# A change to a kernel

A Trainium2 kernel in raw Bass. Each change is traced through the code before it is run; then its result is given, and at the end why.

## The inputs

From the reference program:

~~~python
kernel_name = 'mk_xattn_ffn_d1_seqx_r8_5ac541'
~~~

The reference program's inputs, by name, type and shape:

~~~text
x: float32 [8, 56, 256]
ctx_2048: float32 [8, 1500, 256]
mask_BxSx4224_bf0: bool [8, 56, 528]
L0_xattn_wq: float32 [256, 256]
L0_xattn_wk: float32 [256, 256]
L0_xattn_wv: float32 [256, 256]
L0_xattn_wo: float32 [256, 256]
L0_ffn_router_w: float32 [8, 256]
L0_ffn_gate_w: float32 [8, 512, 256]
L0_ffn_up_w: float32 [8, 512, 256]
L0_ffn_down_w: float32 [8, 256, 512]
~~~

## The kernel

This version passes the check below.

~~~python
from contextlib import ExitStack
import numpy as np
import concourse.bass as bass
from concourse import mybir
F32 = mybir.dt.float32
F32R = mybir.dt.float32r
I32 = mybir.dt.int32
ALU = mybir.AluOpType
ACT = mybir.ActivationFunctionType
AXX = mybir.AxisListType.X
P = 128
B, SQ, D = 8, 56, 256
KV = 1500
E, I = 8, 512
HALF = P // 2
PAIRS = B // 2
KD = D // P
CH = 12
CP = KV // CH
SB = 3
SC = KV // SB
GC = CH // SB
BANK = 512
TOK = B * SQ
PT = 2 * SQ
IC = I // P
UNITS = E * IC
CCOLS = (2 * KD + KD) * P
WCOLS = IC * CCOLS
TSLOTS, NSLOTS = 3, 4
LO_DVE = 2 * IC
HT = TOK // 2
SCALE = 1.0 / 16.0
EPS = 1e-5
TOP_P = 0.9
MASKED = -3.0e38
WARM = 22
IDENT_STEPS, CONSTS = 2, 10
def build(nc, x, wproj, rw, ctx_t, ctx_n, wffn, out):
    with ExitStack() as ctx:
        def sb(name, shape, dt=F32):
            return ctx.enter_context(nc.sbuf_tensor(name, shape, dt))
        def pb(name, cols):
            return ctx.enter_context(nc.psum_tensor(name, [P, cols], F32))
        def sem(name):
            return ctx.enter_context(nc.semaphore(name))
        scores = pb("scores", SB * BANK)
        tail = pb("tail", BANK)
        ptb = [pb(f"ptb{i}", BANK) for i in range(2)]
        ob = pb("ob", BANK)
        mb = pb("mb", BANK)
        gate_ps = [scores[:, 0:TOK], scores[:, 2 * BANK:2 * BANK + TOK]]
        up_ps = [scores[:, BANK:BANK + TOK], ob[:, 0:TOK]]
        y_ps = [ptb[0][:, 0:TOK], ptb[1][:, 0:TOK]]
        gate_bank = [ptb[0][:, 0:TOK] if u == 2 else gate_ps[u % 2] for u in range(UNITS)]
        up_bank = [ptb[1][:, 0:TOK] if u == 2 else up_ps[u % 2] for u in range(UNITS)]
        wb_ps = tail[:, 0:TOK]
        pt_banks = [ptb[0][:, :], ptb[1][:, :], scores[:, 2 * BANK:3 * BANK], scores[:, BANK:2 * BANK]]
        x2T_cols = tail[:, P:3 * P].rearrange("p (k t) -> p k t", k=KD)
        xnT_banks = [ptb, [scores[:, 2 * BANK:3 * BANK], tail]]
        q_banks = [[ob, mb], ptb]
        k_banks = [ob, mb]
        v_banks = ptb
        logit_cols = tail[:, 3 * P:3 * P + E]
        ring = [sb(f"ring{i}", [P, WCOLS]) for i in range(TSLOTS)]
        rows = [sb(f"rows{i}", [P, CH * D]) for i in range(NSLOTS)]
        whi = [sb(f"whi{i}", [P, WCOLS], F32R) for i in range(2)]
        wlo = [sb(f"wlo{i}", [P, WCOLS], F32R) for i in range(2)]
        x0 = sb("x0", [P, PAIRS, D])
        x1 = sb("x1", [P, PAIRS, D])
        xn = sb("xn", [P, PAIRS, D])
        xnT = sb("xnT", [P, KD, PAIRS * P])
        qT = sb("qT", [P, KD, PAIRS * P])
        kT = sb("kT", [P, KD, PAIRS * P])
        vn = sb("vn", [P, PAIRS, D])
        wp = sb("wp", [P, 4, KD, D])
        rws = sb("rws", [P, KD, E])
        probs = sb("probs", [P, KV + P])
        probsT = sb("probsT", [P, (CH + 1) * P])
        tails = sb("tails", [P, P])
        on = sb("on", [P, D])
        oT = sb("oT", [P, D])
        x2T = sb("x2T", [P, KD, P])
        x2hi = sb("x2hi", [P, KD, TOK], F32R)
        x2lo = sb("x2lo", [P, KD, TOK], F32R)
        hhi = [sb(f"hhi{i}", [P, TOK], F32R) for i in range(2)]
        hlo = [sb(f"hlo{i}", [P, TOK], F32R) for i in range(2)]
        ident = sb("ident", [P, P])
        mask = sb("mask", [P, P])
        below = sb("below", [P, E, E])
        self32 = x1[0:2 * E, :, :].rearrange("r n d -> r (n d)").rearrange("r (e m) -> r e m", e=E)
        sel = sb("sel", [2 * E, E, P], F32R)
        w16 = sb("w16", [P, PAIRS, 2 * E], F32R)
        w16T = sb("w16T", [2 * E, TOK], F32R)
        stats = sb("stats", [P, PAIRS, 6])
        mv = sb("mv", [P, PAIRS, 2])
        nr = sb("nr", [P, 5, PAIRS])
        mx = sb("mx", [P, 4 * PAIRS])
        nm = sb("nm", [P, PAIRS])
        rs = sb("rs", [P, 4 * PAIRS])
        rsum = sb("rsum", [P, PAIRS])
        rinv = sb("rinv", [P, PAIRS])
        rt = sb("rt", [P, PAIRS, 8])
        pr = sb("pr", [P, PAIRS, E])
        rex = sb("rex", [P, E])
        sil = [rows[0][:, i * BANK:i * BANK + TOK] for i in range(2)]
        sw = [rows[0][:, (2 + i) * BANK:(2 + i) * BANK + TOK] for i in range(2)]
        hid = [rows[0][:, (4 + i) * BANK:(4 + i) * BANK + TOK] for i in range(2)]
        wbs = [rows[1][:, i * BANK:i * BANK + TOK] for i in range(2)]
        fin = rows[1][:, 2 * BANK:2 * BANK + PAIRS * D].rearrange("p (n d) -> p n d", n=PAIRS)
        cmp = sb("cmp", [P, 3, E, E])
        before = sb("before", [P, E, 2, E])
        pn = sb("pn", [P, E])
        rw8 = sb("rw8", [P, E])
        x_in, wp_in, rw_in = sem("x_in"), sem("wp_in"), sem("rw_in")
        ring_in = [sem(f"ring_in{i}") for i in range(TSLOTS)]
        rows_in = [[sem(f"rows_in{i}_{part}") for part in range(2)] for i in range(NSLOTS)]
        expert0_in = sem("expert0_in")
        consts_ready, sel_ready = sem("consts_ready"), sem("sel_ready")
        dve_step = sem("dve_step")
        xn_ready, xnT_ps, xnT_act, xnT_dve = sem("xn_ready"), sem("xnT_ps"), sem("xnT_act"), sem("xnT_dve")
        q_ps, q_act, q_dve = sem("q_ps"), sem("q_act"), sem("q_dve")
        k_ps, k_act, k_dve = sem("k_ps"), sem("k_act"), sem("k_dve")
        v_ps, v_act, v_dve = sem("v_ps"), sem("v_act"), sem("v_dve")
        score_ps, tail_ps, negmax_ready, exp_done = sem("score_ps"), sem("tail_ps"), sem("negmax_ready"), sem("exp_done")
        pt_ps, pt_act, pt_dve, pv_ps = sem("pt_ps"), sem("pt_act"), sem("pt_dve"), sem("pv_ps")
        on_ready, oT_ps, oT_ready, wo_ps = sem("on_ready"), sem("oT_ps"), sem("oT_ready"), sem("wo_ps")
        x1_ready, xn2_ready, x2T_ps = sem("x1_ready"), sem("xn2_ready"), sem("x2T_ps")
        x2f_ready, x2hi_ready, x2lo_ready = sem("x2f_ready"), sem("x2hi_ready"), sem("x2lo_ready")
        logit_ps, rmax_ready, rexp_done, w16_ready = sem("logit_ps"), sem("rmax_ready"), sem("rexp_done"), sem("w16_ready")
        w16T_ps, w16T_ready, wb_ps_ready, wb_ready = sem("w16T_ps"), sem("w16T_ready"), sem("wb_ps_ready"), sem("wb_ready")
        gate_ready, up_ready, silu_done = sem("gate_ready"), sem("up_ready"), sem("silu_done")
        sw_done, hid_done, hhi_done, hlo_done = sem("sw_done"), sem("hid_done"), sem("hhi_done"), sem("hlo_done")
        whi_done, wlo_pool, wlo_done, down_done = sem("whi_done"), sem("wlo_pool"), sem("wlo_done"), sem("down_done")
        yT_act, yT_dve, y_ps_ready, fin_ready = sem("yT_act"), sem("yT_dve"), sem("y_ps_ready"), sem("fin_ready")
        out_done = sem("out_done")
        block = ctx.enter_context(nc.Block())
        def score_bank(j):
            return scores[:, j * BANK:j * BANK + SC]
        def ring_arrived(eng, item):
            eng.wait_ge(ring_in[item % TSLOTS], 16 * (item // TSLOTS + 1))
        def weights_arrived(eng, u):
            if u < IC // 2:
                eng.wait_ge(expert0_in, 16)
            else:
                ring_arrived(eng, B + u // IC)
        def lo_split(eng, u):
            eng.wait_ge(*((wlo_pool, u + 1) if u < LO_DVE else (wlo_done, u + 1 - LO_DVE)))
        def chunk_cols(u):
            return slice(u % IC * CCOLS, (u % IC + 1) * CCOLS)
        def packed(u):
            return ring[(B + u // IC) % TSLOTS][:, chunk_cols(u)]
        def rows_arrived(eng, b, part):
            eng.wait_ge(rows_in[b % NSLOTS][part], 16 * (b // NSLOTS + 1))
        def halves(ap):
            return ap.rearrange("p k (h s) -> p k h s", h=2)[:, :, :, 0:SQ]
        def tiles(w, u):
            t = [w[u // IC % 2][:, u % IC * CCOLS + i * P:u % IC * CCOLS + (i + 1) * P] for i in range(3 * KD)]
            return t[0:KD], t[KD:2 * KD], t[2 * KD:3 * KD]
        @block.sync
        def _(sp):
            sp.dma_start(x0[:, :, :], x).then_inc(x_in, 16)
            sp.dma_start(wp[:, :, :, :], wproj).then_inc(wp_in, 16)
            sp.dma_start(rws[:, :, :], rw).then_inc(rw_in, 16)
            def load_columns(b):
                if b >= TSLOTS:
                    sp.wait_ge(score_ps, SB * ((b - TSLOTS) // 2 + 1))
                sp.dma_start(ring[b % TSLOTS][:, 0:KD * KV], ctx_t[b]).then_inc(ring_in[b % TSLOTS], 16)
            def load_rows(b, part):
                if b >= NSLOTS:
                    sp.wait_ge(pv_ps, (b - NSLOTS) // 2 + 1)
                c = slice(part * CH * D // 2, (part + 1) * CH * D // 2)
                sp.dma_start(rows[b % NSLOTS][:, c], ctx_n[b, :, c]).then_inc(rows_in[b % NSLOTS][part], 16)
            def load_expert(e):
                item = B + e
                if e < TSLOTS:
                    sp.wait_ge(score_ps, SB * ((item - TSLOTS) // 2 + 1))
                else:
                    sp.wait_ge(whi_done, IC * (e - TSLOTS + 1))
                    lo_split(sp, IC * (e - TSLOTS + 1) - 1)
                slot, h = ring[item % TSLOTS], WCOLS // 2
                if e == 0:
                    sp.dma_start(slot[:, 0:h], wffn[e, :, 0:h]).then_inc(expert0_in, 16)
                    sp.dma_start(slot[:, h:WCOLS], wffn[e, :, h:WCOLS]).then_inc(ring_in[item % TSLOTS], 16)
                else:
                    sp.dma_start(slot[:, :], wffn[e]).then_inc(ring_in[item % TSLOTS], 16)
            for m in range(PAIRS + 1):
                if m < PAIRS:
                    load_columns(2 * m)
                    if m == 1:
                        load_rows(0, 0)
                        load_rows(1, 0)
                    load_columns(2 * m + 1)
                for part in range(2):
                    for b in (2 * m - 2, 2 * m - 1):
                        if m > 1 or m == 1 and part == 1:
                            load_rows(b, part)
            for e in range(E):
                load_expert(e)
            out_v = out.rearrange("(n h) s d -> h s n d", h=2)
            for n in (0, 2):
                sp.wait_ge(fin_ready, n + 2)
                sp.dma_start(out_v[0, :, n:n + 2, :], fin[0:SQ, n:n + 2, :]).then_inc(out_done, 16)
            sp.wait_ge(out_done, 16 * PAIRS)
        @block.gpsimd
        def _(pool):
            built = [0]
            def made(ins):
                built[0] += 1
                ins.then_inc(consts_ready, 1)
                pool.wait_ge(consts_ready, built[0])
            made(pool.memset(ident[:, :], 0.0))
            made(pool.affine_select(out=ident[:, :], in_=ident[:, :], compare_op=ALU.not_equal, fill=1.0, base=0,
                                    pattern=[[-1, P]], channel_multiplier=1))
            made(pool.memset(mask[:, :], MASKED))
            made(pool.memset(mask[0:HALF, 0:SQ], 0.0))
            made(pool.memset(mask[HALF:P, HALF:HALF + SQ], 0.0))
            made(pool.memset(below[:, :, :], 0.0))
            made(pool.affine_select(out=below[:, :, :], in_=below[:, :, :], compare_op=ALU.is_ge, fill=1.0, base=0,
                                    pattern=[[-1, E], [1, E]], channel_multiplier=0))
            made(pool.memset(self32, 0.0))
            for part in range(2):
                made(pool.affine_select(out=self32, in_=self32, compare_op=ALU.not_equal, fill=1.0, base=-part * E,
                                        pattern=[[-1, E], [0, P]], channel_multiplier=1))
            assert built[0] == CONSTS
            for u in range(LO_DVE):
                weights_arrived(pool, u)
                pool.wait_ge(whi_done, u + 1)
                pool.tensor_tensor(wlo[u // IC][:, chunk_cols(u)], packed(u), whi[u // IC][:, chunk_cols(u)].bitcast(F32),
                                   ALU.subtract).then_inc(wlo_pool, 1)
                pool.wait_ge(wlo_pool, u + 1)
        @block.scalar
        def _(act):
            def split_hi(u):
                weights_arrived(act, u)
                if u >= 2 * IC:
                    act.wait_ge(down_done, u - 2 * IC + 1)
                act.copy(whi[u // IC % 2][:, chunk_cols(u)], packed(u)).then_inc(whi_done, 1)
            def q_to_sbuf(h):
                act.wait_ge(q_ps, 2 * h + 1)
                c = slice(h * D, (h + 1) * D)
                act.activation(qT[:, 0, c], q_banks[h][0][:, c], ACT.Copy, scale=SCALE).then_inc(q_act, 1)
            act.wait_ge(xnT_ps, 1)
            act.copy(xnT[:, 0, 0:D], xnT_banks[0][0][:, 0:D]).then_inc(xnT_act, 1)
            q_to_sbuf(0)
            act.wait_ge(xnT_ps, 3)
            act.copy(xnT[:, 0, D:2 * D], xnT_banks[1][0][:, D:2 * D]).then_inc(xnT_act, 1)
            q_to_sbuf(1)
            act.wait_ge(k_ps, 1)
            act.copy(kT[:, 0, :], k_banks[0][:, :]).then_inc(k_act, 1)
            act.wait_ge(v_ps, 1)
            act.copy(vn[:, 0:2, :], v_banks[0][:, :]).then_inc(v_act, 1)
            for m in range(PAIRS + 3):
                n, o, x, r = m, m - 1, m - 2, m - 3
                if 0 <= r:
                    act.wait_ge(rmax_ready, r + 1)
                    act.activation(pr[:, r, :], logit_cols, ACT.Exp, bias=rt[:, r, 0:1],
                                   accum_out=rt[:, r, 1:2]).then_inc(rexp_done, 1)
                if n < PAIRS:
                    act.wait_ge(negmax_ready, n + 1)
                    if n >= 1:
                        act.wait_ge(pt_ps, 4 * n)
                    for j in range(SB):
                        act.activation(probs[:, j * SC:(j + 1) * SC], score_bank(j), ACT.Exp, bias=nm[:, n:n + 1],
                                       accum_out=rs[:, 4 * n + j:4 * n + j + 1]).then_inc(exp_done, 1)
                    act.activation(probs[:, KV:KV + P], tails[:, :], ACT.Exp, bias=nm[:, n:n + 1],
                                   accum_out=rs[:, 4 * n + 3:4 * n + 4]).then_inc(exp_done, 1)
                if m in (PAIRS, PAIRS + 1):
                    for j in range(IC):
                        split_hi(IC * (m - PAIRS) + j)
                if n < PAIRS:
                    for j in (0, 2):
                        act.wait_ge(pt_ps, 4 * n + j + 1)
                        if n >= 1 and j == 0:
                            act.wait_ge(pv_ps, n)
                        act.copy(probsT[0:CP, j * BANK:(j + 1) * BANK], pt_banks[j][0:CP, :]).then_inc(pt_act, 1)
                if 0 <= x < PAIRS:
                    act.wait_ge(x2T_ps, x + 1)
                    if x >= 1:
                        act.wait_ge(logit_ps, x)
                    act.copy(x2T[:, :, :], x2T_cols).then_inc(x2f_ready, 1)
                    act.copy(x2hi[:, :, x * PT:(x + 1) * PT].rearrange("p k (h s) -> p k h s", h=2),
                             halves(x2T_cols)).then_inc(x2hi_ready, 1)
                if 0 <= o < PAIRS:
                    act.wait_ge(oT_ps, o + 1)
                    if o >= 1:
                        act.wait_ge(wo_ps, o)
                    act.copy(oT[:, :], mb[:, 0:D]).then_inc(oT_ready, 1)
            def silu(u):
                act.wait_ge(gate_ready, u + 1)
                if u >= 2:
                    act.wait_ge(sw_done, u - 1)
                act.activation(sil[u % 2], gate_bank[u], ACT.Silu).then_inc(silu_done, 1)
            def hidden_hi(u):
                act.wait_ge(hid_done, u + 1)
                if u >= 2:
                    act.wait_ge(down_done, u - 1)
                act.copy(hhi[u % 2][:, :], hid[u % 2]).then_inc(hhi_done, 1)
            def weights_to_sbuf(e):
                act.wait_ge(wb_ps_ready, e + 1)
                if e >= 2:
                    act.wait_ge(hid_done, IC * (e - 1))
                act.copy(wbs[e % 2], wb_ps).then_inc(wb_ready, 1)
            silu(0)
            silu(1)
            act.wait_ge(w16T_ps, 1)
            act.copy(w16T[:, :].rearrange("r (n h s) -> r n h s", n=PAIRS, h=2),
                     halves(mb[0:2 * E, :].rearrange("r (n t) -> r n t", n=PAIRS))).then_inc(w16T_ready, 1)
            weights_to_sbuf(0)
            hidden_hi(0)
            silu(2)
            hidden_hi(1)
            silu(3)
            hidden_hi(2)
            weights_to_sbuf(1)
            hidden_hi(3)
            split_hi(2 * IC)
            for u in range(IC, UNITS):
                silu(u)
                hidden_hi(u)
                if u + IC + 1 < UNITS:
                    split_hi(u + IC + 1)
                if u % IC == 2 and u // IC + 1 < E:
                    weights_to_sbuf(u // IC + 1)
            act.wait_ge(down_done, UNITS)
            act.copy(halves(xnT[:, 0, :].rearrange("p (n t) -> p n t", n=PAIRS)),
                     y_ps[0].rearrange("p (n h s) -> p n h s", n=PAIRS, h=2)).then_inc(yT_act, 1)
            out_v = out.rearrange("(n h) s d -> h s n d", h=2)
            for n in (0, 2):
                act.wait_ge(fin_ready, n + 2)
                act.dma_start(out_v[1, :, n:n + 2, :], fin[HALF:HALF + SQ, n:n + 2, :]).then_inc(out_done, 16)
            act.wait_ge(out_done, 16 * PAIRS)
        @block.vector
        def _(dve):
            steps = [0]
            def link(ins):
                steps[0] += 1
                ins.then_inc(dve_step, 1)
                dve.wait_ge(dve_step, steps[0])
            def layernorm(src, lo, hi, ready):
                for n in range(lo, hi):
                    ins = dve.bn_stats(stats[:, n, :], src[:, n, :])
                link(ins)
                for n in range(lo, hi):
                    ins = dve.bn_aggr(mv[:, n, :], stats[:, n, :])
                link(ins)
                z, s = nr[:, 3, lo:hi], nr[:, 4, lo:hi]
                link(dve.tensor_scalar(nr[:, 0, lo:hi], mv[:, lo:hi, 1], EPS, 256.0 / 9.0, ALU.add, ALU.mult))
                dve.tensor_scalar(nr[:, 1, lo:hi], mv[:, lo:hi, 1], EPS, 64.0 / 9.0, ALU.add, ALU.mult)
                link(dve.tensor_scalar(z.bitcast(I32), nr[:, 0, lo:hi].bitcast(I32), -0.5,
                                       float(0x5F3759DF - 2 ** 31), ALU.mult, ALU.add))
                def squared(v):
                    if hi - lo == 1:
                        link(dve.scalar_tensor_tensor(s, z, v, z, ALU.mult, ALU.mult))
                    else:
                        link(dve.tensor_tensor(s, z, z, ALU.mult))
                        link(dve.tensor_tensor(s, s, v, ALU.mult))
                squared(nr[:, 0, lo:hi])
                link(dve.scalar_tensor_tensor(z, s, -3.0, z, ALU.add, ALU.mult))
                squared(nr[:, 1, lo:hi])
                link(dve.scalar_tensor_tensor(nr[:, 2, lo:hi], s, -10.0 / 3.0, s, ALU.add, ALU.mult))
                link(dve.scalar_tensor_tensor(z, nr[:, 2, lo:hi], 5.0, z, ALU.add, ALU.mult))
                for n in range(lo, hi):
                    dve.tensor_scalar(xn[:, n, :], src[:, n, :], mv[:, n, 0:1], z[:, n - lo:n - lo + 1],
                                      ALU.subtract, ALU.mult).then_inc(ready, 1)
            def q_to_sbuf(h):
                dve.wait_ge(q_ps, 2 * h + 2)
                c = slice(h * D, (h + 1) * D)
                dve.tensor_scalar(qT[:, 1, c], q_banks[h][1][:, c], SCALE, None, ALU.mult).then_inc(q_dve, 1)
            dve.wait_ge(x_in, 16)
            layernorm(x0, 0, PAIRS, xn_ready)
            for h in range(2):
                c = slice(h * D, (h + 1) * D)
                dve.wait_ge(xnT_ps, 2 * h + 2)
                dve.tensor_copy(xnT[:, 1, c], xnT_banks[h][1][:, c]).then_inc(xnT_dve, 1)
                q_to_sbuf(h)
            dve.wait_ge(consts_ready, CONSTS)
            dve.tensor_copy(sel[:, :, :], self32).then_inc(sel_ready, 1)
            def router_max(r):
                dve.wait_ge(logit_ps, r + 1)
                dve.tensor_reduce(rt[:, r, 0:1], logit_cols, AXX, ALU.max, negate=True).then_inc(rmax_ready, 1)
            def router_weights(r):
                dve.wait_ge(rexp_done, r + 1)
                p, total = pr[:, r, :], rt[:, r, 1:2]
                pf = p.rearrange("q (a f) -> q a f", a=1).broadcast_to([P, E, E])
                pe = p.rearrange("q (f a) -> q f a", a=1).broadcast_to([P, E, E])
                dve.tensor_tensor(cmp[:, 0], pf, pe, ALU.is_gt)
                dve.tensor_tensor(cmp[:, 1], pf, pe, ALU.is_equal)
                dve.reciprocal(rt[:, r, 2:3], total)
                dve.tensor_scalar(rt[:, r, 3:4], total, TOP_P, None, ALU.mult)
                link(dve.tensor_tensor(cmp[:, 2], below[:, :, :], pf, ALU.mult))
                dve.tensor_tensor(before[:, :, 0, :], cmp[:, 0], pf, ALU.mult)
                dve.tensor_scalar(pn[:, :], p, rt[:, r, 2:3], None, ALU.mult)
                link(dve.tensor_tensor(before[:, :, 1, :], cmp[:, 1], cmp[:, 2], ALU.mult))
                link(dve.tensor_reduce(rex[:, :], before[:, :, :, :].rearrange("q e a f -> q e (a f)"), AXX, ALU.add))
                link(dve.scalar_tensor_tensor(rw8[:, :], rex[:, :], rt[:, r, 3:4], pn[:, :], ALU.is_le, ALU.mult))
                link(dve.tensor_copy(w16[:, r, 0:E], rw8[:, :]))
                dve.tensor_tensor(w16[:, r, E:2 * E], rw8[:, :], w16[:, r, 0:E].bitcast(F32),
                                  ALU.subtract).then_inc(w16_ready, 1)
            for m in range(PAIRS + 3):
                n, o, x, r = m, m - 1, m - 2, m - 3
                if n < PAIRS:
                    for j in range(SB):
                        dve.wait_ge(score_ps, SB * n + j + 1)
                        dve.tensor_reduce(mx[:, 4 * n + j:4 * n + j + 1], score_bank(j), AXX, ALU.max)
                    if n == 0:
                        dve.wait_ge(k_ps, 2)
                        dve.tensor_copy(kT[:, 1, :], k_banks[1][:, :]).then_inc(k_dve, 1)
                if 0 <= r:
                    router_max(r)
                if n < PAIRS:
                    dve.wait_ge(tail_ps, n + 1)
                    if n >= 1:
                        dve.wait_ge(exp_done, 4 * n)
                    link(dve.tensor_tensor(tails[:, :], tail[:, 0:P], mask[:, :], ALU.add))
                    link(dve.tensor_reduce(mx[:, 4 * n + 3:4 * n + 4], tails[:, :], AXX, ALU.max))
                    dve.tensor_reduce(nm[:, n:n + 1], mx[:, 4 * n:4 * n + 4], AXX, ALU.max,
                                      negate=True).then_inc(negmax_ready, 1)
                    if n == 0:
                        dve.wait_ge(v_ps, 2)
                        dve.tensor_copy(vn[:, 2:4, :], v_banks[1][:, :]).then_inc(v_dve, 1)
                if 0 <= x < PAIRS:
                    dve.wait_ge(wo_ps, x + 1)
                    dve.tensor_tensor(x1[:, x, :], x0[:, x, :], mb[:, D:2 * D], ALU.add).then_inc(x1_ready, 1)
                    dve.wait_ge(x1_ready, x + 1)
                    layernorm(x1, x, x + 1, xn2_ready)
                if 0 <= r and m != PAIRS:
                    router_weights(r)
                if 0 <= o < PAIRS:
                    dve.wait_ge(exp_done, 4 * o + 4)
                    link(dve.tensor_reduce(rsum[:, o:o + 1], rs[:, 4 * o:4 * o + 4], AXX, ALU.add))
                    link(dve.reciprocal(rinv[:, o:o + 1], rsum[:, o:o + 1]))
                    dve.wait_ge(pv_ps, o + 1)
                    if o >= 1:
                        dve.wait_ge(oT_ps, o)
                    dve.tensor_scalar(on[:, :], ob[:, 0:D], rinv[:, o:o + 1], None, ALU.mult).then_inc(on_ready, 1)
                if n < PAIRS:
                    dve.wait_ge(pt_ps, 4 * n + 2)
                    if n >= 1:
                        dve.wait_ge(pv_ps, n)
                    dve.tensor_copy(probsT[0:CP, BANK:2 * BANK], pt_banks[1][0:CP, :]).then_inc(pt_dve, 1)
                    dve.wait_ge(pt_ps, 4 * n + 4)
                    dve.tensor_copy(probsT[:, CH * P:(CH + 1) * P], pt_banks[SB][:, 0:P]).then_inc(pt_dve, 1)
                if 0 <= x < PAIRS:
                    dve.wait_ge(x2hi_ready, x + 1)
                    dve.tensor_tensor(x2lo[:, :, x * PT:(x + 1) * PT].rearrange("p k (h s) -> p k h s", h=2),
                                      halves(x2T_cols),
                                      x2hi[:, :, x * PT:(x + 1) * PT].bitcast(F32).rearrange("p k (h s) -> p k h s", h=2),
                                      ALU.subtract).then_inc(x2lo_ready, 1)
                if m == PAIRS:
                    router_weights(r)
            def gated(u):
                dve.wait_ge(silu_done, u + 1)
                dve.wait_ge(up_ready, u + 1)
                dve.tensor_tensor(sw[u % 2], sil[u % 2], up_bank[u], ALU.mult).then_inc(sw_done, 1)
            def weighted(u):
                dve.wait_ge(sw_done, u + 1)
                if u % IC == 0:
                    dve.wait_ge(wb_ready, u // IC + 1)
                dve.tensor_tensor(hid[u % 2], sw[u % 2], wbs[u // IC % 2], ALU.mult).then_inc(hid_done, 1)
                dve.wait_ge(hhi_done, u + 1)
                if u >= 2:
                    dve.wait_ge(down_done, u - 1)
                dve.tensor_tensor(hlo[u % 2][:, :], hid[u % 2], hhi[u % 2][:, :].bitcast(F32),
                                  ALU.subtract).then_inc(hlo_done, 1)
            def split_lo(u):
                dve.wait_ge(whi_done, u + 1)
                dve.tensor_tensor(wlo[u // IC % 2][:, chunk_cols(u)], packed(u),
                                  whi[u // IC % 2][:, chunk_cols(u)].bitcast(F32), ALU.subtract).then_inc(wlo_done, 1)
            gated(0)
            gated(1)
            for u in range(2, IC):
                weighted(u - 2)
                gated(u)
            weighted(IC - 2)
            weighted(IC - 1)
            split_lo(2 * IC)
            for u in range(IC, UNITS):
                gated(u)
                weighted(u)
                if u + IC + 1 < UNITS:
                    split_lo(u + IC + 1)
            dve.wait_ge(down_done, UNITS)
            dve.tensor_copy(halves(xnT[:, 1, :].rearrange("p (n t) -> p n t", n=PAIRS)),
                            y_ps[1].rearrange("p (n h s) -> p n h s", n=PAIRS, h=2)).then_inc(yT_dve, 1)
            for n in range(PAIRS):
                src = (scores[:, n * BANK:n * BANK + D] if n < SB else tail[:, 0:D])
                dve.wait_ge(y_ps_ready, n + 1)
                dve.tensor_tensor(fin[:, n, :], x1[:, n, :], src, ALU.add).then_inc(fin_ready, 1)
        @block.tensor
        def _(pe):
            mm = nc.tensor.matmul
            def transpose(dst, src, last=None):
                ins = nc.tensor.transpose(dst, src, ident[0:src.shape[0], 0:src.shape[0]])
                if last is not None:
                    ins.then_inc(last, 1)
            pe.wait_ge(consts_ready, IDENT_STEPS)
            for i in range(WARM):
                mm(tail[:, 0:P], ident[:, :], ident[:, :], start=True, stop=True)
            def project_queries(h):
                pe.wait_ge(xnT_act, h + 1)
                pe.wait_ge(xnT_dve, h + 1)
                c = slice(h * D, (h + 1) * D)
                for m in range(KD):
                    for k in range(KD):
                        ins = mm(q_banks[h][m][:, c], wp[:, 0, k, m * P:(m + 1) * P], xnT[:, k, c], start=k == 0,
                                 stop=k == KD - 1)
                    ins.then_inc(q_ps, 1)
            def project_keys(m):
                pe.wait_ge(*((q_act, 1), (q_dve, 1))[m])
                for k in range(KD):
                    ins = mm(k_banks[m][:, :], wp[:, 1, k, m * P:(m + 1) * P], xnT[:, k, :], start=k == 0,
                             stop=k == KD - 1)
                ins.then_inc(k_ps, 1)
            def project_values(i):
                pe.wait_ge(*((q_act, 2), (q_dve, 2))[i])
                for n in (2 * i, 2 * i + 1):
                    for k in range(KD):
                        ins = mm(v_banks[i][:, (n % 2) * D:(n % 2 + 1) * D], xnT[:, k, n * P:(n + 1) * P],
                                 wp[:, 2, k, :], start=k == 0, stop=k == KD - 1)
                ins.then_inc(v_ps, 1)
            for h in range(2):
                pe.wait_ge(xn_ready, 2 * h + 2)
                for k in range(KD):
                    for n in (2 * h, 2 * h + 1):
                        transpose(xnT_banks[h][k][:, n * P:(n + 1) * P], xn[:, n, k * P:(k + 1) * P], xnT_ps if n % 2 else None)
                if h == 0:
                    pe.wait_ge(wp_in, 16)
                project_queries(h)
            project_keys(0)
            def logits(r):
                pe.wait_ge(x2f_ready, r + 1)
                pe.wait_ge(x2lo_ready, r + 1)
                if r == 0:
                    pe.wait_ge(rw_in, 16)
                for k in range(KD):
                    ins = mm(logit_cols, x2T[:, k, :], rws[:, k, :], start=k == 0, stop=k == KD - 1)
                ins.then_inc(logit_ps, 1)
            def gate_up(u, tokens=slice(0, TOK)):
                pe.wait_ge(whi_done, u + 1)
                lo_split(pe, u)
                (gate_hi, up_hi, _), (gate_lo, up_lo, _) = tiles(whi, u), tiles(wlo, u)
                for dst, hi, lo, ready, freed in ((gate_bank[u], gate_hi, gate_lo, gate_ready, silu_done),
                                                  (up_bank[u], up_hi, up_lo, up_ready, sw_done)):
                    if u > 2:
                        pe.wait_ge(freed, 1 if u == 4 else u - 1)
                    n = 0
                    for k in range(KD):
                        for w, xx in ((hi, x2hi), (hi, x2lo), (lo, x2hi)):
                            ins = mm(dst[:, tokens], w[k], xx[:, k, tokens], start=n == 0, stop=n == 3 * KD - 1)
                            n += 1
                    if tokens.stop == TOK:
                        ins.then_inc(ready, 1)
            def down(u):
                hi, lo = tiles(whi, u)[2], tiles(wlo, u)[2]
                pe.wait_ge(hhi_done, u + 1)
                pe.wait_ge(hlo_done, u + 1)
                for m in range(KD):
                    for i, (w, h) in enumerate(((hi, hhi), (hi, hlo), (lo, hhi))):
                        ins = mm(y_ps[m], w[m], h[u % 2][:, :], start=u == 0 and i == 0,
                                 stop=u == UNITS - 1 and i == 2)
                ins.then_inc(down_done, 1)
            def weight_rows(e):
                if e >= 1:
                    pe.wait_ge(wb_ready, e)
                mm(wb_ps, sel[:, e, :], w16T[:, :], start=True, stop=True).then_inc(wb_ps_ready, 1)
            def output_projection(x):
                pe.wait_ge(oT_ready, x + 1)
                for k in range(KD):
                    ins = mm(mb[:, D:2 * D], oT[:, k * P:(k + 1) * P], wp[:, 3, k, :], start=k == 0, stop=k == KD - 1)
                ins.then_inc(wo_ps, 1)
            def weighted_sum(o, j):
                pe.wait_ge(*((pt_dve, 2 * o + 1) if j % 2 else (pt_act, 2 * o + j // 2 + 1)))
                for c in range(GC * j, GC * (j + 1)):
                    if c % (CH // 2) == 0:
                        rows_arrived(pe, 2 * o, c // (CH // 2))
                        rows_arrived(pe, 2 * o + 1, c // (CH // 2))
                    for h in range(2):
                        mm(ob[h * HALF:(h + 1) * HALF, 0:D], probsT[0:CP, c * P + h * HALF:c * P + (h + 1) * HALF],
                           rows[(2 * o + h) % NSLOTS][0:CP, c * D:(c + 1) * D], start=c == 0, stop=False,
                           tile_position=(0, h * HALF), skip_group_check=True)
            for m in range(PAIRS + 3):
                n, o, x, r = m, m - 1, m - 2, m - 3
                if n < PAIRS:
                    ring_arrived(pe, 2 * n)
                    ring_arrived(pe, 2 * n + 1)
                    for j in range(SB):
                        if n >= 1:
                            pe.wait_ge(*((exp_done, 4 * n - 3), (pt_dve, 2 * n), (pt_act, 2 * n))[j])
                        for k in range(KD):
                            for h in range(2):
                                ins = mm(scores[h * HALF:(h + 1) * HALF, j * BANK:j * BANK + SC],
                                         qT[:, k, n * P + h * HALF:n * P + (h + 1) * HALF],
                                         ring[(2 * n + h) % TSLOTS][:, k * KV + j * SC:k * KV + (j + 1) * SC],
                                         start=k == 0, stop=k == KD - 1, tile_position=(0, h * HALF))
                        ins.then_inc(score_ps, 1)
                if n == 0:
                    project_keys(1)
                    project_values(0)
                    pe.wait_ge(k_act, 1)
                    pe.wait_ge(k_dve, 1)
                if n < PAIRS:
                    if 0 <= r:
                        logits(r)
                    if 0 <= x:
                        output_projection(x)
                if n < PAIRS:
                    if 0 <= x:
                        pe.wait_ge(x2lo_ready, x)
                    if 0 <= r:
                        pe.wait_ge(rexp_done, r + 1)
                    for k in range(KD):
                        ins = mm(tail[:, 0:P], qT[:, k, n * P:(n + 1) * P], kT[:, k, n * P:(n + 1) * P],
                                 start=k == 0, stop=k == KD - 1)
                    ins.then_inc(tail_ps, 1)
                    if n == 0:
                        project_values(1)
                if 0 <= o < PAIRS:
                    if o >= 1:
                        pe.wait_ge(on_ready, o)
                    weighted_sum(o, 0)
                if n >= PAIRS:
                    if r < PAIRS:
                        logits(r)
                    if x < PAIRS:
                        output_projection(x)
                if x == PAIRS - 1:
                    gate_up(0, slice(0, HT))
                    gate_up(1, slice(0, HT))
                if 0 <= o < PAIRS:
                    for j in range(1, SB):
                        weighted_sum(o, j)
                    pe.wait_ge(pt_dve, 2 * o + 2)
                    if o == 0:
                        pe.wait_ge(v_act, 1)
                        pe.wait_ge(v_dve, 1)
                    mm(ob[:, 0:D], probsT[:, CH * P:(CH + 1) * P], vn[:, o, :], start=False, stop=True,
                       skip_group_check=True).then_inc(pv_ps, 1)
                if n < PAIRS:
                    for j in range(SB + 1):
                        pe.wait_ge(exp_done, 4 * n + j + 1)
                        if n >= 1 and j < 2:
                            pe.wait_ge(pt_dve if j else pt_act, 2 * n - 1)
                        if n == 0 and j < 2:
                            pe.wait_ge(v_dve if j else v_act, 1)
                        if j < SB:
                            for i in range(GC):
                                c = GC * j + i
                                transpose(pt_banks[j][0:CP, i * P:(i + 1) * P], probs[:, c * CP:(c + 1) * CP],
                                          pt_ps if i == GC - 1 else None)
                        else:
                            transpose(pt_banks[SB][:, 0:P], probs[:, KV:KV + P], pt_ps)
                if 0 <= x < PAIRS:
                    pe.wait_ge(xn2_ready, x + 1)
                    if x >= 1:
                        pe.wait_ge(rexp_done, x)
                    for k in range(KD):
                        transpose(x2T_cols[:, k, :], xn[:, x, k * P:(k + 1) * P], x2T_ps if k == KD - 1 else None)
                    if x == PAIRS - 1:
                        gate_up(2, slice(0, HT))
                if 0 <= o < PAIRS:
                    pe.wait_ge(on_ready, o + 1)
                    if o >= 1:
                        pe.wait_ge(x1_ready, o)
                    for k in range(KD):
                        transpose(mb[:, k * P:(k + 1) * P], on[:, k * P:(k + 1) * P], oT_ps if k == KD - 1 else None)
            gate_up(0, slice(HT, TOK))
            gate_up(1, slice(HT, TOK))
            pe.wait_ge(w16_ready, PAIRS)
            for n in range(PAIRS):
                transpose(mb[0:2 * E, n * P:(n + 1) * P], w16[:, n, :].bitcast(F32), w16T_ps if n == PAIRS - 1 else None)
            gate_up(2, slice(HT, TOK))
            pe.wait_ge(w16T_ready, 1)
            pe.wait_ge(sel_ready, 1)
            pe.wait_ge(rexp_done, PAIRS)
            weight_rows(0)
            gate_up(3)
            gate_up(4)
            pe.wait_ge(silu_done, 3)
            pe.wait_ge(sw_done, 3)
            down(0)
            down(1)
            weight_rows(1)
            down(2)
            for u in range(5, UNITS):
                gate_up(u)
                down(u - 2)
                if u % IC == 3 and u // IC + 1 < E:
                    weight_rows(u // IC + 1)
            down(UNITS - 2)
            down(UNITS - 1)
            pe.wait_ge(yT_act, 1)
            pe.wait_ge(yT_dve, 1)
            for n in range(PAIRS):
                dst = scores[:, n * BANK:n * BANK + D] if n < SB else tail[:, 0:D]
                for k in range(KD):
                    transpose(dst[:, k * P:(k + 1) * P], xnT[:, k, n * P:(n + 1) * P], y_ps_ready if k == KD - 1 else None)
def kernel(x, ctx_2048, mask_BxSx4224_bf0, L0_xattn_wq, L0_xattn_wk, L0_xattn_wv, L0_xattn_wo,
           L0_ffn_router_w, L0_ffn_gate_w, L0_ffn_up_w, L0_ffn_down_w):
    import concourse.bacc as bacc
    from concourse.bass_utils import run_bass_kernel_spmd
    x = np.asarray(x)
    ctx = np.asarray(ctx_2048)
    xp = np.zeros((2, HALF, PAIRS, D), x.dtype)
    xp[:, :SQ] = x.reshape(PAIRS, 2, SQ, D).transpose(1, 2, 0, 3)
    proj = np.stack([np.asarray(w).T.reshape(KD, P, D).transpose(1, 0, 2)
                     for w in (L0_xattn_wq, L0_xattn_wk, L0_xattn_wv, L0_xattn_wo)], axis=1)
    router = np.asarray(L0_ffn_router_w).T.reshape(KD, P, E).transpose(1, 0, 2)
    ctx_t = ctx.reshape(B, CP, CH, KD, P).transpose(0, 4, 3, 2, 1).reshape(B, P, KD * KV)
    ctx_n = np.zeros((B, P, CH * D), ctx.dtype)
    ctx_n[:, :CP] = ctx.reshape(B, CP, CH * D)
    def by_chunk(w):
        return np.asarray(w).reshape(E, IC, P, KD, P).transpose(0, 4, 1, 3, 2).reshape(E, P, IC, KD * P)
    down = np.asarray(L0_ffn_down_w).reshape(E, D, IC, P).transpose(0, 3, 2, 1)
    wffn = np.concatenate([by_chunk(L0_ffn_gate_w), by_chunk(L0_ffn_up_w), down], axis=3).reshape(E, P, WCOLS)
    arrays = {"xp": xp.reshape(P, PAIRS, D), "wproj": proj, "router": router,
              "ctx_t": ctx_t, "ctx_n": ctx_n, "wffn": wffn}
    arrays = {k: np.ascontiguousarray(v) for k, v in arrays.items()}
    nc = bacc.Bacc("TRN2", target_bir_lowering=False, num_devices=1)
    args = [nc.dram_tensor(k, v.shape, mybir.dt.from_np(v.dtype), kind="ExternalInput").ap() for k, v in arrays.items()]
    args.append(nc.dram_tensor("out", (B, SQ, D), F32, kind="ExternalOutput").ap())
    build(nc, *args)
    result = run_bass_kernel_spmd(nc, [arrays], core_ids=[0])
    return result.results[0]["out"]
~~~

## The check

Each version is built for the chip and then run in the instruction-level simulator with its race detector on. The run must end, and the outputs must be finite and agree with the reference within bounds. A version can fail by a data race, a semaphore race, a deadlock, NaN or inf, wrong values, a read of memory that it has not written, or a refusal by the build. The simulator fills memory that was never written with NaN and refuses most reads of bytes that still belong to an earlier tile.

## Change 1, to the kernel above

~~~diff
--- before.py
+++ after.py
@@ -112,7 +112,7 @@
         before = sb("before", [P, E, 2, E])
         pn = sb("pn", [P, E])
         rw8 = sb("rw8", [P, E])
-        x_in, wp_in, rw_in = sem("x_in"), sem("wp_in"), sem("rw_in")
+        x_in, wp_in, wo_in, rw_in = sem("x_in"), sem("wp_in"), sem("wo_in"), sem("rw_in")
         ring_in = [sem(f"ring_in{i}") for i in range(TSLOTS)]
         rows_in = [[sem(f"rows_in{i}_{part}") for part in range(2)] for i in range(NSLOTS)]
         expert0_in = sem("expert0_in")
@@ -146,6 +146,8 @@
                 ring_arrived(eng, B + u // IC)
         def lo_split(eng, u):
             eng.wait_ge(*((wlo_pool, u + 1) if u < LO_DVE else (wlo_done, u + 1 - LO_DVE)))
+        def token_parts(u):
+            return [slice(0, HT), slice(HT, TOK)] if u == UNITS - 1 else [slice(0, TOK)]
         def chunk_cols(u):
             return slice(u % IC * CCOLS, (u % IC + 1) * CCOLS)
         def packed(u):
@@ -160,8 +162,7 @@
         @block.sync
         def _(sp):
             sp.dma_start(x0[:, :, :], x).then_inc(x_in, 16)
-            sp.dma_start(wp[:, :, :, :], wproj).then_inc(wp_in, 16)
-            sp.dma_start(rws[:, :, :], rw).then_inc(rw_in, 16)
+            sp.dma_start(wp[:, 0:3, :, :], wproj[:, 0:3]).then_inc(wp_in, 16)
             def load_columns(b):
                 if b >= TSLOTS:
                     sp.wait_ge(score_ps, SB * ((b - TSLOTS) // 2 + 1))
@@ -191,6 +192,9 @@
                         load_rows(0, 0)
                         load_rows(1, 0)
                     load_columns(2 * m + 1)
+                if m == 1:
+                    sp.dma_start(wp[:, 3, :, :], wproj[:, 3]).then_inc(wo_in, 16)
+                    sp.dma_start(rws[:, :, :], rw).then_inc(rw_in, 16)
                 for part in range(2):
                     for b in (2 * m - 2, 2 * m - 1):
                         if m > 1 or m == 1 and part == 1:
@@ -240,11 +244,11 @@
                 act.wait_ge(q_ps, 2 * h + 1)
                 c = slice(h * D, (h + 1) * D)
                 act.activation(qT[:, 0, c], q_banks[h][0][:, c], ACT.Copy, scale=SCALE).then_inc(q_act, 1)
-            act.wait_ge(xnT_ps, 1)
-            act.copy(xnT[:, 0, 0:D], xnT_banks[0][0][:, 0:D]).then_inc(xnT_act, 1)
+            for h in range(2):
+                c = slice(h * D, (h + 1) * D)
+                act.wait_ge(xnT_ps, 2 * h + 1)
+                act.copy(xnT[:, 0, c], xnT_banks[h][0][:, c]).then_inc(xnT_act, 1)
             q_to_sbuf(0)
-            act.wait_ge(xnT_ps, 3)
-            act.copy(xnT[:, 0, D:2 * D], xnT_banks[1][0][:, D:2 * D]).then_inc(xnT_act, 1)
             q_to_sbuf(1)
             act.wait_ge(k_ps, 1)
             act.copy(kT[:, 0, :], k_banks[0][:, :]).then_inc(k_act, 1)
@@ -292,10 +296,11 @@
                     act.wait_ge(sw_done, u - 1)
                 act.activation(sil[u % 2], gate_bank[u], ACT.Silu).then_inc(silu_done, 1)
             def hidden_hi(u):
-                act.wait_ge(hid_done, u + 1)
-                if u >= 2:
-                    act.wait_ge(down_done, u - 1)
-                act.copy(hhi[u % 2][:, :], hid[u % 2]).then_inc(hhi_done, 1)
+                for i, t in enumerate(token_parts(u)):
+                    act.wait_ge(hid_done, u + 1 + i)
+                    if u >= 2:
+                        act.wait_ge(down_done, u - 1)
+                    act.copy(hhi[u % 2][:, t], hid[u % 2][:, t]).then_inc(hhi_done, 1)
             def weights_to_sbuf(e):
                 act.wait_ge(wb_ps_ready, e + 1)
                 if e >= 2:
@@ -323,8 +328,10 @@
                 if u % IC == 2 and u // IC + 1 < E:
                     weights_to_sbuf(u // IC + 1)
             act.wait_ge(down_done, UNITS)
-            act.copy(halves(xnT[:, 0, :].rearrange("p (n t) -> p n t", n=PAIRS)),
-                     y_ps[0].rearrange("p (n h s) -> p n h s", n=PAIRS, h=2)).then_inc(yT_act, 1)
+            for h in range(2):
+                c, t = slice(h * D, (h + 1) * D), slice(h * HT, (h + 1) * HT)
+                act.copy(halves(xnT[:, 0, c].rearrange("p (n t) -> p n t", n=2)),
+                         y_ps[0][:, t].rearrange("p (n h s) -> p n h s", n=2, h=2)).then_inc(yT_act, 1)
             out_v = out.rearrange("(n h) s d -> h s n d", h=2)
             for n in (0, 2):
                 act.wait_ge(fin_ready, n + 2)
@@ -373,7 +380,8 @@
                 c = slice(h * D, (h + 1) * D)
                 dve.wait_ge(xnT_ps, 2 * h + 2)
                 dve.tensor_copy(xnT[:, 1, c], xnT_banks[h][1][:, c]).then_inc(xnT_dve, 1)
-                q_to_sbuf(h)
+            q_to_sbuf(0)
+            q_to_sbuf(1)
             dve.wait_ge(consts_ready, CONSTS)
             dve.tensor_copy(sel[:, :, :], self32).then_inc(sel_ready, 1)
             def router_max(r):
@@ -457,12 +465,15 @@
                 dve.wait_ge(sw_done, u + 1)
                 if u % IC == 0:
                     dve.wait_ge(wb_ready, u // IC + 1)
-                dve.tensor_tensor(hid[u % 2], sw[u % 2], wbs[u // IC % 2], ALU.mult).then_inc(hid_done, 1)
-                dve.wait_ge(hhi_done, u + 1)
-                if u >= 2:
-                    dve.wait_ge(down_done, u - 1)
-                dve.tensor_tensor(hlo[u % 2][:, :], hid[u % 2], hhi[u % 2][:, :].bitcast(F32),
-                                  ALU.subtract).then_inc(hlo_done, 1)
+                for t in token_parts(u):
+                    dve.tensor_tensor(hid[u % 2][:, t], sw[u % 2][:, t], wbs[u // IC % 2][:, t],
+                                      ALU.mult).then_inc(hid_done, 1)
+                for i, t in enumerate(token_parts(u)):
+                    dve.wait_ge(hhi_done, u + 1 + i)
+                    if u >= 2:
+                        dve.wait_ge(down_done, u - 1)
+                    dve.tensor_tensor(hlo[u % 2][:, t], hid[u % 2][:, t], hhi[u % 2][:, t].bitcast(F32),
+                                      ALU.subtract).then_inc(hlo_done, 1)
             def split_lo(u):
                 dve.wait_ge(whi_done, u + 1)
                 dve.tensor_tensor(wlo[u // IC % 2][:, chunk_cols(u)], packed(u),
@@ -481,8 +492,10 @@
                 if u + IC + 1 < UNITS:
                     split_lo(u + IC + 1)
             dve.wait_ge(down_done, UNITS)
-            dve.tensor_copy(halves(xnT[:, 1, :].rearrange("p (n t) -> p n t", n=PAIRS)),
-                            y_ps[1].rearrange("p (n h s) -> p n h s", n=PAIRS, h=2)).then_inc(yT_dve, 1)
+            for h in range(2):
+                c, t = slice(h * D, (h + 1) * D), slice(h * HT, (h + 1) * HT)
+                dve.tensor_copy(halves(xnT[:, 1, c].rearrange("p (n t) -> p n t", n=2)),
+                                y_ps[1][:, t].rearrange("p (n h s) -> p n h s", n=2, h=2)).then_inc(yT_dve, 1)
             for n in range(PAIRS):
                 src = (scores[:, n * BANK:n * BANK + D] if n < SB else tail[:, 0:D])
                 dve.wait_ge(y_ps_ready, n + 1)
@@ -524,9 +537,9 @@
                 for k in range(KD):
                     for n in (2 * h, 2 * h + 1):
                         transpose(xnT_banks[h][k][:, n * P:(n + 1) * P], xn[:, n, k * P:(k + 1) * P], xnT_ps if n % 2 else None)
-                if h == 0:
-                    pe.wait_ge(wp_in, 16)
-                project_queries(h)
+            pe.wait_ge(wp_in, 16)
+            project_queries(0)
+            project_queries(1)
             project_keys(0)
             def logits(r):
                 pe.wait_ge(x2f_ready, r + 1)
@@ -553,18 +566,22 @@
                         ins.then_inc(ready, 1)
             def down(u):
                 hi, lo = tiles(whi, u)[2], tiles(wlo, u)[2]
-                pe.wait_ge(hhi_done, u + 1)
-                pe.wait_ge(hlo_done, u + 1)
-                for m in range(KD):
-                    for i, (w, h) in enumerate(((hi, hhi), (hi, hlo), (lo, hhi))):
-                        ins = mm(y_ps[m], w[m], h[u % 2][:, :], start=u == 0 and i == 0,
-                                 stop=u == UNITS - 1 and i == 2)
+                parts = token_parts(u)
+                for p, t in enumerate(parts):
+                    pe.wait_ge(hhi_done, u + 1 + p)
+                    pe.wait_ge(hlo_done, u + 1 + p)
+                    for m in range(KD):
+                        for i, (w, h) in enumerate(((hi, hhi), (hi, hlo), (lo, hhi))):
+                            ins = mm(y_ps[m][:, t], w[m], h[u % 2][:, t], start=u == 0 and i == 0,
+                                     stop=u == UNITS - 1 and p == len(parts) - 1 and i == 2)
                 ins.then_inc(down_done, 1)
             def weight_rows(e):
                 if e >= 1:
                     pe.wait_ge(wb_ready, e)
                 mm(wb_ps, sel[:, e, :], w16T[:, :], start=True, stop=True).then_inc(wb_ps_ready, 1)
             def output_projection(x):
+                if x == 0:
+                    pe.wait_ge(wo_in, 16)
                 pe.wait_ge(oT_ready, x + 1)
                 for k in range(KD):
                     ins = mm(mb[:, D:2 * D], oT[:, k * P:(k + 1) * P], wp[:, 3, k, :], start=k == 0, stop=k == KD - 1)
@@ -582,6 +599,9 @@
             for m in range(PAIRS + 3):
                 n, o, x, r = m, m - 1, m - 2, m - 3
                 if n < PAIRS:
+                    if n == 0:
+                        pe.wait_ge(q_act, 1)
+                        pe.wait_ge(q_dve, 1)
                     ring_arrived(pe, 2 * n)
                     ring_arrived(pe, 2 * n + 1)
                     for j in range(SB):
@@ -689,9 +709,9 @@
                     weight_rows(u // IC + 1)
             down(UNITS - 2)
             down(UNITS - 1)
-            pe.wait_ge(yT_act, 1)
-            pe.wait_ge(yT_dve, 1)
             for n in range(PAIRS):
+                pe.wait_ge(yT_act, n // 2 + 1)
+                pe.wait_ge(yT_dve, n // 2 + 1)
                 dst = scores[:, n * BANK:n * BANK + D] if n < SB else tail[:, 0:D]
                 for k in range(KD):
                     transpose(dst[:, k * P:(k + 1) * P], xnT[:, k, n * P:(n + 1) * P], y_ps_ready if k == KD - 1 else None)
~~~

### Trace

1. Hunks in order.
- A new semaphore `wo_in`.
- `token_parts(u)`: two column slices when `u == UNITS - 1`, otherwise one.
- SP loads `wp[:, 0:3]` first under `wp_in`. `wp[:, 3]` (`wo_in`) and `rws` (`rw_in`) move to m == 1.
- ACT start: both `xnT[:, 0, c]` copies, then both q copies.
- `hidden_hi`: loops over parts with `hid_done`, `hhi_done`, `hhi`.
- ACT end: the `y_ps[0]` copy is split in two, `yT_act` reaches 2.
- DVE start: the same reorder for `xnT[:, 1]` and `qT[:, 1]`.
- `weighted`: `hid` and `hlo` by parts.
- DVE end: the `y_ps[1]` copy is split, `yT_dve` reaches 2.
- PE start: all transposes, then `wp_in`, then both query projections.
- `down`: by parts, with one `down_done`.
- `output_projection(0)` waits `wo_in`. Scores at n == 0 wait `q_act` 1 and `q_dve` 1.
- The final transposes wait `n // 2 + 1`.

2. Split weight load. Who reads `wp`? Queries use index 0, keys 1, values 2, all inside `0:3` and behind `pe.wait_ge(wp_in, 16)`. Index 3 is read only in `output_projection`, whose first call (x=0) waits `wo_in` 16; later calls follow it on PE. `rws` is read in `logits`, where r == 0 waits `rw_in` 16. Each semaphore has one DMA, so 16 means all data landed, which is the count the Trainium skill's DMA page requires. Shapes: `wproj[:, 3]` is [128, 2, 256] and so is `wp[:, 3, :, :]`. The two DMAs touch disjoint bytes.

3. Can moving these loads cause a cycle? SP at m=1 issues columns 2, rows (0,0) and (1,0), then columns 3 after `score_ps >= 3*((3-3)//2+1) = 3`, then the two loads. The three score increments come at n=0 and need ring items 0 and 1, already issued at m=0. The first `wo_in` wait on PE is at m=2 (n=2, x=0), after scores n=2. Those need items 4 and 5, which SP issues at m=2, behind the two loads and behind `score_ps` 3 (item 4) and 6 (item 5), both met by n=0 and n=1. Row loads up to b=3 do not wait. No loop of waits forms.

4. PE start, real values. Transposes: h=0 puts k=0 in ptb0[0:256] and k=1 in ptb1[0:256], `xnT_ps` 1 and 2. h=1 puts k=0 in scores bank 2 columns 256:512 and k=1 in tail columns 256:512, `xnT_ps` 3 and 4. None waits on q. ACT waits 1, copies, waits 3, copies. DVE waits 2, copies, waits 4, copies. PE can write scores bank 2 and tail while the readers are on ptb0 and ptb1: different banks.

5. Is a query bank still being read when written? `project_queries(0)` writes ob and mb columns 0:256, fresh banks, after `xnT_act` 1 and `xnT_dve` 1. `project_queries(1)` writes ptb0 and ptb1 columns 256:512. The h=0 readers of those banks finished before `xnT_act` 2 and `xnT_dve` 2, which it waits for. `q_ps` goes 1 (ob), 2 (mb), 3 (ptb0), 4 (ptb1). ACT takes 1 and 3, DVE 2 and 4. While ACT reads ob, PE may be in mb or ptb; `project_keys(0)` takes ob only after `q_act` 1. `project_keys(1)` takes mb after `q_dve` 1. Values take ptb0 after `q_act` 2 and ptb1 after `q_dve` 2. Every reuse has its own wait.

6. The old interleave gave scores an implied `q_dve` 1, through `xnT_dve` 2 following the q copy. That implication is gone. Scores n=0 read `qT[:, k, 0:128]` for k=0 and 1, and the added waits `q_act` 1 and `q_dve` 1 cover it; n=1 reads columns 128:256, the same copies. n=2 and 3 read 256:512, behind `project_values(0)` and `(1)` at n=0, which waited on 2. Bank 2 of scores was released by `xnT_act` 2, tail by `xnT_dve` 2.

7. Does `project_keys(0)` see all of `xnT`? It reads 512 columns on both k, and comes after `project_queries(1)`, which held both counts at 2.

8. Last unit, u=31. `hid_done` stands at 31 after unit 30. DVE writes hid[1] columns 0:224 (32) and 224:448 (33). ACT waits 32, copies, `hhi_done` 32, then waits 33, copies, 33. DVE waits `hhi_done` 32 for hlo part 0 and 33 for part 1; `hlo_done` reaches 32 then 33. DVE issues both hid increments before waiting, so no cycle forms. Its read of its own `hid` is ordered through `hid_done` to ACT and `hhi_done` back. For u=0 and u=30 there is one part and the counts match the old ones.

9. Buffer reuse at u=31: hhi[1] and hlo[1] were read by down(29), covered by `down_done` 30 on both engines. PE issues down(29) in its loop at u=31 before down(30) and down(31), so that wait is satisfiable. hid[1] was read by ACT at u=29, and DVE saw `hhi_done` 30. ACT writing hhi columns 224:448 during PE's part 0 touches disjoint bytes.

10. `down(31)`: p=0 waits 32/32 and adds into y columns 0:224; p=1 waits 33/33 and adds into 224:448. Does the accumulation stay valid? The only start was at u=0, over all 448 columns, so every written bit is set and both halves add. Units sum once per column: 3 products for each m and part. The stop sits only on p=1, i=2, for each m. The PSUM page says `last_mm` has no effect on the hardware, and the group belongs to the bank, opened once and closed last. Whether the builder wants a stop on every column is not printed; this is the residual doubt. Moving width 224 in F32R is already used by `gate_up(0, slice(0, HT))`.

11. `down_done` gets one increment after p=1, m=1, reaching 32. TensorE matmuls complete in program order by the Trainium skill's TensorE page, so 32 covers both parts and both banks.

12. Output split. `xnT[:, 0, c]` of 256 columns becomes n=2, t=128, and `halves` gives [P,2,2,56]; `y_ps[0][:, t]` of 224 gives [P,2,2,56]. h=0 covers pairs 0 and 1, h=1 pairs 2 and 3. PE waits 1 for n=0,1 and 2 for n=2,3, for both semaphores, matching the columns read. Padding columns keep earlier finite xn values.

13. Bank use there: transposes write scores 0, 1, 2 and tail, while ACT reads ptb0 and DVE ptb1. The previous readers of scores (silu, gated) and of tail precede `yT_act` 1 and `yT_dve` 1 on their engines. DVE issues both copies before waiting on `y_ps_ready`, and that wait puts its fin reads of scores behind PE's writes.

14. Weighing: no race, cycle or unwritten read was found. The riskiest new access is scores n=0 reading `qT[:, 1, 0:128]`, closed by `pe.wait_ge(q_dve, 1)`. Next is the half-width y accumulation, closed by the single start at u=0 and the stop on the last part. The forecast is that the version passes.

Verdict before the run: it passes the check (chance of passing: 93 in 100).

### Result

The version passed the check.

## Why change 1 passed

A near version failed with a data race:

~~~text
RaceCondition: Single-core race (core 0)
READ(qT) without proper synchronization with prior op WRITE(qT) which is DVE instruction #25, but this READ is only synchronized with DVE instructions through #24.
Prior Instruction I-620 : DVE TensorScalarPtr wait:S[q_ps]>=2 out=[dt.float32@qT_set+512:[[1024, 128], [1, 256]]] in=[dt.float32@mb_set:[[512, 128], [1, 256]], 0.0625] op0=AluOpType.mult reverse0=False op1=AluOpType.bypass reverse1=False apply_transpose=False is_tensor_scalar_addr=False is_scalar_tensor_tensor=False is_tensor_tensor_scan=False negate_second_output=False  update:S[q_dve]++1
[cut]
~~~

From that version to this one (the hunks that bear on the fault; 7 others are left out):

~~~diff
--- before.py
+++ after.py
@@ -588,4 +600,7 @@
                 n, o, x, r = m, m - 1, m - 2, m - 3
                 if n < PAIRS:
+                    if n == 0:
+                        pe.wait_ge(q_act, 1)
+                        pe.wait_ge(q_dve, 1)
                     ring_arrived(pe, 2 * n)
                     ring_arrived(pe, 2 * n + 1)
~~~

The easiest place to break was the first score matmul with k = 1, which reads `qT[:, k, n * P + h * HALF:...]` at n == 0. The reorder lets DVE issue both `xnT[:, 1, c]` copies before `q_to_sbuf(0)`. Of DVE's semaphores, `project_queries(1)` waits only for `xnT_dve` 2, so that count no longer implies that the first `qT[:, 1, 0:256]` write is done. Before the change it did, because the q copy stood between the two xnT copies.

`project_keys(0)` waits only for `q_act` 1, and the `q_dve` waits of `project_keys(1)` and `project_values(1)` come after the scores. At n == 0, `pe.wait_ge(q_dve, 1)` restores the order. The added `pe.wait_ge(q_act, 1)` repeats what `project_keys(0)` already holds.

The near version lacks both waits. Its message names DVE instruction #25, I-620, writing `qT_set+512` over 256 columns from `mb_set` with `update:S[q_dve]++1`: the h = 0 copy into `qT[:, 1, 0:256]`. The read is synchronized only through #24, likely the second xnT copy. The reader is not named, but is likely the n == 0 score matmul with k = 1. The rule comes from the message and the code: a cross-engine read needs a wait that covers the write.

The trace in hindsight. The forecast was right. Step 6 decided it: it found the lost `xnT_dve` 2 implication and closed it with the two added waits; step 14 named the same read as the riskiest. Step 10 left open whether the builder wants a stop on every column of the split y accumulation; the pass settles that build and simulator accept it, and says nothing about the chip. Its numbers recount: 224-column halves, and `hid_done`, `hhi_done` and `hlo_done` all ending at 33 with `down_done` at 32.

To carry over. When copies on one engine are reordered, list each reader whose order rested on a later semaphore of that engine implying an earlier write, and check that it now waits on the write's own semaphore or on an increment that still follows the write.
